# A change to a kernel

A Trainium2 kernel in Tile for eight cores. Each change is traced through the code before it is run; then its result is given, and at the end why.

## The inputs

From the reference program:

~~~python
kernel_name = 'mk_seq_preln_d1_jaxref_r8_4b14d4'
_drawn_inputs = setup_float32
def setup_float32(seed: int=0):
    np.random.seed(seed)
    _w = jnp.asarray
    def _L0_attn_setup():
        import jax, jax.numpy as jnp
        import numpy as np
        HEADS = 16
        def _fm(t):
            return jax.nn.elu(t) + 1.0
        key = jax.random.key(0)
        ks = jax.random.split(key, 9)
        B, N, D = (4, 1024, 128)
        s = 1.0 / np.sqrt(D)
        return {'x': jax.random.normal(ks[0], (B, N, D), dtype=jnp.float32), 'wq': jax.random.normal(ks[1], (D, D), dtype=jnp.float32) * s, 'bq': jnp.zeros((D,), dtype=jnp.float32), 'wk': jax.random.normal(ks[2], (D, D), dtype=jnp.float32) * s, 'bk': jnp.zeros((D,), dtype=jnp.float32), 'wv': jax.random.normal(ks[3], (D, D), dtype=jnp.float32) * s, 'bv': jnp.zeros((D,), dtype=jnp.float32), 'wo': jax.random.normal(ks[4], (D, D), dtype=jnp.float32) * s, 'bo': jnp.zeros((D,), dtype=jnp.float32)}
    _L0_attn_in = _L0_attn_setup()
    def _L0_ffn_setup():
        import jax, jax.numpy as jnp
        import numpy as np
        B, S, D, E, F = (2, 256, 128, 8, 512)
        key = jax.random.key(0)
        ks = jax.random.split(key, 4)
        return {'hidden_states': jax.random.normal(ks[0], (B, S, D), dtype=jnp.float32), 'Wr': jax.random.normal(ks[1], (D, E), dtype=jnp.float32) * (1.0 / np.sqrt(D)), 'W1': jax.random.normal(ks[2], (E, D, F), dtype=jnp.float32) * (1.0 / np.sqrt(D)), 'b1': jnp.zeros((E, F), dtype=jnp.float32), 'W2': jax.random.normal(ks[3], (E, F, D), dtype=jnp.float32) * (1.0 / np.sqrt(F)), 'b2': jnp.zeros((E, D), dtype=jnp.float32)}
    _L0_ffn_in = _L0_ffn_setup()
    _d = {'L0_attn_x': _L0_attn_in['x'], 'L0_attn_wq': _L0_attn_in['wq'], 'L0_attn_bq': _L0_attn_in['bq'], 'L0_attn_wk': _L0_attn_in['wk'], 'L0_attn_bk': _L0_attn_in['bk'], 'L0_attn_wv': _L0_attn_in['wv'], 'L0_attn_bv': _L0_attn_in['bv'], 'L0_attn_wo': _L0_attn_in['wo'], 'L0_attn_bo': _L0_attn_in['bo'], 'L0_ffn_Wr': _L0_ffn_in['Wr'], 'L0_ffn_W1': _L0_ffn_in['W1'], 'L0_ffn_b1': _L0_ffn_in['b1'], 'L0_ffn_W2': _L0_ffn_in['W2'], 'L0_ffn_b2': _L0_ffn_in['b2']}
    _x0 = _d['L0_attn_x']
    _d['L0_attn_x'] = jax.random.normal(jax.random.fold_in(jax.random.key(0), 1), (4, 512, 128), dtype=_x0.dtype)
    del _x0
    return _d
def setup_float32(seed=0):
    import zlib
    import numpy as np
    out = dict(_drawn_inputs(seed))
    spreads = {'L0_attn_bq': (0.0, 2.0),
     'L0_attn_bk': (0.0, 2.0),
     'L0_attn_bv': (0.0, 0.1),
     'L0_attn_bo': (0.0, 0.1),
     'L0_ffn_b1': (0.0, 0.314),
     'L0_ffn_b2': (0.0, 0.1)}
    factors = {}
    for name, (base, spread) in spreads.items():
        noise = np.random.default_rng([zlib.crc32(name.encode()), seed]).standard_normal(out[name].shape)
        drawn = base * np.exp(spread * noise) if base else spread * noise
        out[name] = jnp.asarray(drawn.astype(out[name].dtype))
    for name, factor in factors.items():
        out[name] = (out[name] * factor).astype(out[name].dtype)
    return out
def setup_inputs():
    return {k: jnp.asarray(v).astype(jnp.bfloat16) for k, v in setup_float32(0).items()}
~~~

## The kernel

This version passes the check below.

~~~python
from concourse import bass, libnrt, mybir
F32 = mybir.dt.float32
BF = mybir.dt.bfloat16
U32 = mybir.dt.uint32
I32 = mybir.dt.int32
ACT = mybir.ActivationFunctionType
ALU = mybir.AluOpType
AX = mybir.AxisListType
ENG = mybir.EngineType
CAP = 64
def input_shard_spec():
    return {"L0_attn_x": (("core_a", "core_b"), None, None)}
def kernel(tc, ins, outs):
    nc = tc.nc
    out = outs[0]
    W = {k.replace("L0_attn_", "").replace("L0_ffn_", ""): v[tuple(slice(None) for _ in v.shape)] for k, v in ins.items()}
    V, S, T, G, Y = nc.vector, nc.scalar, nc.tensor, nc.gpsimd, nc.sync
    with tc.sbuf_pool(name="sb", bufs=1) as sb, tc.psum_pool(name="ps", bufs=1) as ps:
        def st(shape, dt=BF, name=None):
            return sb.tile(shape, dt, name=name, tag=name)
        def bank(b, shape, name, dt=F32):
            return ps.tile(shape, dt, name=name, tag=f"b{b}")
        with tc.manual_schedule(engines={ENG.PE, ENG.Activation, ENG.DVE, ENG.Pool, ENG.SP}):
            body(tc, nc, W, V, S, T, G, Y, st, bank, out)
def body(tc, nc, W, V, S, T, G, Y, st, bank, out):
    xa = st([128, 4, 128], name="xa")
    wkvq = st([128, 384], name="wkvq")
    wr = st([128, 8], name="wr")
    wo = st([128, 128], name="wo")
    bo = st([128, 1], name="bo")
    w1 = st([128, 8, 512], name="w1")
    w2 = st([128, 8, 512], name="w2")
    bkq = st([128, 256], name="bkq")
    b1 = st([128, 512], name="b1")
    b2 = st([128, 128], name="b2")
    BO = st([128, 264], name="BO")
    row = st([128, 2, 8], name="row")
    vb1 = st([128, 256], name="vb1")
    Y.dma_start(out=xa[:], in_=W["x"][0].rearrange("(p j) d -> p j d", j=4))
    S.dma_start(out=wkvq[:, 0:128], in_=W["wk"])
    ones = st([128, 128], name="ones")
    eights = st([128, 128], name="eights")
    V.memset(ones[:], 1.0)
    V.memset(bkq[:], 0.0)
    V.memset(bkq[0:2, :], 1.0)
    ones4 = ones[:].unsqueeze(1).broadcast_to([128, 4, 128])
    Y.dma_start(out=bkq[0:1, 0:128], in_=W["bk"].unsqueeze(0))
    S.dma_start(out=wkvq[:, 128:256], in_=W["wv"])
    S.preload_act_table_set("natural_log_exp_and_others")
    Y.dma_start(out=wkvq[:, 256:384], in_=W["wq"])
    Y.dma_start(out=bkq[0:1, 128:256], in_=W["bq"].unsqueeze(0))
    Y.dma_start(out=wo[:], in_=W["wo"])
    Y.dma_start(out=wr[:], in_=W["Wr"])
    Y.dma_start(out=w1[:], in_=W["W1"].rearrange("e d f -> d e f"))
    Y.dma_start(out=w2[:], in_=W["W2"].rearrange("e (p c) d -> p e (c d)", c=4))
    epsc = st([128, 1], F32, name="epsc")
    epsz = st([128, 1], F32, name="epsz")
    neg1 = st([128, 1], F32, name="neg1")
    V.memset(epsc[:], 1e-5)
    V.memset(neg1[:], -1.0)
    V.memset(epsz[:], 1e-6)
    CW = st([128, 272], name="CW")
    C, ident = CW[:, 0:128], CW[:, 128:256]
    G.affine_select(ident, ones[:], [[-1, 128]], ALU.is_equal, 0.0, base=0, channel_multiplier=1)
    G.dma_start(out=vb1[:, 0:128], in_=W["bv"].unsqueeze(0).broadcast_to([128, 128]))
    G.dma_start(out=bo[:], in_=W["bo"].unsqueeze(1))
    hpl = G.partition_id() % 2
    G.memset(vb1[:, 128:256], 1.0)
    bm = st([128, 128], name="bm")
    bmt = st([128, 128], name="bmt")
    G.affine_select(bmt[:].rearrange("p (a b) -> p a b", b=8), ones[:].rearrange("p (a b) -> p a b", b=8),
                    [[-8, 16], [0, 8]], ALU.is_ge, 0.0, base=0, channel_multiplier=1)
    G.affine_select(bm[:].rearrange("p (a b) -> p a b", b=8), bmt[:].rearrange("p (a b) -> p a b", b=8),
                    [[8, 16], [0, 8]], ALU.is_ge, 0.0, base=7, channel_multiplier=-1)
    every = [st([128, 8, 128], name=f"every{t}") for t in range(2)]
    V.tensor_scalar(C, ident, 1.0 / 128, None, ALU.subtract)
    V.memset(eights[:], 8.0)
    for t in range(2):
        V.memset(every[t][:], 0.0)
    def spin(b, n, k=4):
        warm = bank(b, [128, 512], f"warm{nc.next_id()}")
        for _ in range(n):
            T.matmul(warm[:, 0:128 * k], ones[:], ones4[:, 0:k, :], start=True, stop=True)
    pT = [bank((1, 5)[g], [128, 2, 128], f"pT{g}", BF) for g in range(2)]
    pcwk = bank(0, [128, 128], "pcwk")
    pbk = bank(2, [128, 128], "pbk")
    pcwv = bank(6, [128, 256], "pcwv")
    wc = st([128, 384], name="wc")
    bk1 = st([128, 128], F32, name="bk1")
    stt = st([128, 4, 6], F32, name="stt")
    mv = st([128, 4, 2], F32, name="mv")
    lnv = st([128, 4], F32, name="lnv")
    rs = st([128, 4], F32, name="rs")
    rso = st([128, 2], name="rso")
    xT = st([128, 4, 128], name="xT")
    xoT = st([128, 2, 128], name="xoT")
    u1 = st([128, 4, 128], F32, name="u1")
    ek = st([128, 4, 128], name="ek")
    kf = st([128, 4, 128], name="kf")
    vs = st([128, 4, 128], name="vs")
    spin(7, 4, 4)
    spin(7, 1, 3)
    for j in range(2):
        T.transpose(pT[0][:, j, :], xa[:, j, :], ident)
    T.matmul(pcwk[:], C, wkvq[:, 0:128], start=True, stop=True)
    for j in range(2):
        T.transpose(pT[1][:, j, :], xa[:, 2 + j, :], ident)
    T.matmul(pbk[:], ones[:], bkq[:, 0:128], start=True, stop=True)
    spin(7, 1, 1)
    for j in range(2):
        V.bn_stats(stt[:, j, :], xa[:, j, :])
    for j in range(2):
        V.bn_aggr(mv[:, j, :], stt[:, j, :])
    V.tensor_copy(xT[:, 0:2, :], pT[0][:])
    S.copy(wc[:, 0:128], pcwk[:])
    S.activation(lnv[:, 0:2], mv[:, 0:2, 1], ACT.Ln, bias=epsc[:], scale=1.0)
    S.copy(bk1[:], pbk[:])
    S.activation(rs[:, 0:2], lnv[:, 0:2], ACT.Exp, scale=-0.5)
    S.copy(xT[:, 2:4, :], pT[1][:])
    for j in range(2, 4):
        V.bn_stats(stt[:, j, :], xa[:, j, :])
    for j in range(2, 4):
        V.bn_aggr(mv[:, j, :], stt[:, j, :])
    S.activation(lnv[:, 2:4], mv[:, 2:4, 1], ACT.Ln, bias=epsc[:], scale=1.0)
    S.activation(rs[:, 2:4], lnv[:, 2:4], ACT.Exp, scale=-0.5)
    pkk = [bank((3, 4)[g], [128, 2, 128], f"pkk{g}") for g in range(2)]
    pv = [bank((0, 2)[g], [128, 2, 128], f"pv{g}") for g in range(2)]
    pwT = bank(1, [128, 128], "pwT", BF)
    woT = st([128, 128], name="woT")
    for i in range(2):
        T.matmul(pkk[0][:, i, :], xT[:, i, :], wc[:, 0:128], start=True, stop=True)
    T.matmul(pcwv[:], C, wkvq[:, 128:384], start=True, stop=True)
    for i in range(2):
        T.matmul(pkk[1][:, i, :], xT[:, 2 + i, :], wc[:, 0:128], start=True, stop=True)
    T.transpose(pwT[:], wo[:], ident)
    G.tensor_copy(xoT[:], xT[:, bass.ds(hpl, 2, step=2), :])
    G.tensor_copy(rso[:], rs[:, bass.ds(hpl, 2, step=2)])
    def k_in(j):
        V.scalar_tensor_tensor(u1[:, j, :], pkk[j // 2][:, j % 2, :], rs[:, j:j + 1], bk1[:], ALU.mult, ALU.add)
    def k_exp(g):
        S.activation(ek[:, 2 * g:2 * g + 2, :], u1[:, 2 * g:2 * g + 2, :], ACT.Exp, bias=neg1[:], scale=1.0)
    def k_out(E, g):
        sl = slice(2 * g, 2 * g + 2)
        E.scalar_tensor_tensor(kf[:, sl, :], ek[:, sl, :], 1.0, u1[:, sl, :], ALU.min, ALU.max)
    k_in(0)
    k_in(1)
    V.tensor_copy(wc[:, 256:384], pcwv[:, 128:256])
    S.copy(wc[:, 128:256], pcwv[:, 0:128])
    k_exp(0)
    for j in range(4):
        T.matmul(pv[j // 2][:, j % 2, :], xT[:, j, :], wc[:, 128:256], start=True, stop=True)
    k_in(2)
    k_in(3)
    prs = bank(1, [128, 2, 128], "prs")
    V.tensor_copy(woT[:], pwT[:])
    for t in range(2):
        T.matmul(prs[:, t, :], rso[:, t:t + 1].broadcast_to([128, 128]), ident, start=True, stop=True)
    xnT = st([128, 2, 128], name="xnT")
    V.tensor_tensor(xnT[:], xoT[:], prs[:], ALU.mult)
    S.activation(vs[:, 0, :], pv[0][:, 0, :], ACT.Copy, scale=rs[:, 0:1])
    k_exp(1)
    V.tensor_scalar(vs[:, 1, :], pv[0][:, 1, :], rs[:, 1:2], None, ALU.mult)
    k_out(V, 0)
    S.activation(vs[:, 2, :], pv[1][:, 0, :], ACT.Copy, scale=rs[:, 2:3])
    S.activation(vs[:, 3, :], pv[1][:, 1, :], ACT.Copy, scale=rs[:, 3:4])
    pset = bank(6, [128, 8], "pset")
    T.matmul(pset[:], C, wr[:], start=True, stop=True)
    pq = bank(5, [128, 2, 128], "pq")
    T.matmul(pq[:], bkq[:, 128:256], ones4[:, 0:2, :], start=True, stop=False)
    T.matmul(pq[:], wc[:, 256:384], xnT[:], start=False, stop=True)
    V.tensor_copy(CW[:, 256:264], pset[:])
    k_out(V, 1)
    V.tensor_tensor(CW[:, 264:272], pset[:], CW[:, 256:264], ALU.subtract)
    eq_ = st([128, 2, 128], name="eq_")
    qT = st([128, 2, 128], name="qT")
    S.activation(eq_[:], pq[:], ACT.Exp, bias=neg1[:], scale=1.0)
    WO = st([128, 264], name="WO")
    G.memset(BO[:], 0.0)
    G.tensor_copy(WO[:, 128:256], wo[:])
    pk = bank(3, [128, 2, 128], "pk")
    for g in range(2):
        for j in (2 * g, 2 * g + 1):
            T.matmul(pk[:], kf[:, j, :], vb1[:], start=(j == 0), stop=False, skip_group_check=True)
            T.matmul(pk[:, 0, :], kf[:, j, :], vs[:, j, :], start=False, stop=(j == 3), skip_group_check=True)
    pset2 = bank(6, [128, 512], "pset2")
    T.matmul(pset2[0:1, 136:400], bo[:], CW[:, 0:264], start=True, stop=True)
    T.matmul(pset2[:, 0:128], woT[:], CW[:, 0:128], start=True, stop=True)
    T.matmul(pset2[:, 128:136], woT[:], CW[:, 256:264], start=True, stop=False)
    T.matmul(pset2[:, 128:136], woT[:], CW[:, 264:272], start=False, stop=True)
    V.scalar_tensor_tensor(qT[:], eq_[:], 1.0, pq[:], ALU.min, ALU.max)
    BD = st([128, 2, 128], name="BD")
    V.tensor_tensor(BD[:], pk[:], bm[:].unsqueeze(1).broadcast_to([128, 2, 128]), ALU.mult)
    S.copy(BO[0:1, :], pset2[0:1, 136:400])
    S.copy(WO[:, 0:128], pset2[:, 0:128])
    S.copy(WO[:, 256:264], pset2[:, 128:136])
    G.memset(b1[:], 0.0)
    G.dma_start(out=b1[0:8, :], in_=W["b1"])
    G.memset(b2[:], 0.0)
    G.dma_start(out=b2[0:8, :], in_=W["b2"])
    io8 = st([128, 2, 8], U32, name="io8")
    G.iota(io8[:], [[0, 2], [1, 8]], base=0, channel_multiplier=0)
    up = st([128, 128], name="up")
    G.affine_select(up[:], eights[:], [[1, 128]], ALU.is_gt, 0.0, base=0, channel_multiplier=-1)
    G.memset(row[:], 0.0)
    G.iota(row[0:1], [[0, 2], [1, 8]], base=-256, channel_multiplier=0, allow_small_or_imprecise_dtypes=True)
    ohs = st([128, 8, CAP], name="ohs")
    G.affine_select(ohs[:], ones[:, 0:CAP].unsqueeze(1).broadcast_to([128, 8, CAP]), [[1, 8], [0, CAP]], ALU.is_equal, 0.0,
                    base=0, channel_multiplier=-1)
    iosl = st([128, 8, CAP], name="iosl")
    G.iota(iosl[:], [[1, 8], [8, CAP]], base=-256, channel_multiplier=0, allow_small_or_imprecise_dtypes=True)
    iocol = st([128, 4], F32, name="iocol")
    G.iota(iocol[0:CAP, :], [[2, 4]], base=-256, channel_multiplier=8, allow_small_or_imprecise_dtypes=True)
    G.iota(iocol[CAP:128, :], [[2, 4]], base=-255, channel_multiplier=8, allow_small_or_imprecise_dtypes=True)
    p2 = bank(0, [128, 2, 256], "p2")
    pl = bank(6, [128, 2, 8], "pl")
    for t in range(2):
        T.matmul(p2[:, t, :], xoT[:, t, :], CW[:, 0:256], start=(t == 0), stop=False, skip_group_check=True)
    lz = st([128, 2, 128], F32, name="lz")
    zz = st([128, 2, 128], F32, name="zz")
    sc = st([128, 2, 128], name="sc")
    pdn = [bank((5, 1)[t], [128, 2, 128], f"pdn{t}") for t in range(2)]
    for t in range(2):
        T.matmul(pdn[t][:, 1, :], BD[:, 1, :], qT[:, t, :], start=True, stop=True)
        T.matmul(pdn[t][:, 0, :], BD[:, 0, :], qT[:, t, :], start=True, stop=True)
    for t in range(2):
        T.matmul(pl[:, t, :], xoT[:, t, :], CW[:, 256:264], start=(t == 0), stop=False, skip_group_check=True)
        T.matmul(pl[:, t, :], xoT[:, t, :], CW[:, 264:272], start=False, stop=False, skip_group_check=True)
    for t in range(2):
        T.matmul(p2[:, t, :], ones[:], BO[:, 0:256], start=False, stop=False, skip_group_check=True)
        T.matmul(pl[:, t, :], ones[:], BO[:, 256:264], start=False, stop=False, skip_group_check=True)
    spin(4, 1, 4)
    pcm = bank(7, [128, 24], "pcm")
    T.matmul(pcm[:, 0:16], ones[:], row[:].rearrange("p a b -> p (a b)"), start=True, stop=False, skip_group_check=True)
    for t in range(2):
        S.activation(lz[:, t, :], pdn[t][:, 1, :], ACT.Ln, bias=epsz[:], scale=1.0)
    for t in range(2):
        S.activation(zz[:, t, :], lz[:, t, :], ACT.Exp, scale=-1.0)
        V.tensor_tensor(sc[:, t, :], pdn[t][:, 0, :], zz[:, t, :], ALU.mult)
    for t in range(2):
        T.matmul(pl[:, t, :], sc[:, t, :], WO[:, 256:264], start=False, stop=True, skip_group_check=True)
        T.matmul(p2[:, t, :], sc[:, t, :], WO[:, 0:256], start=False, stop=True, skip_group_check=True)
    sq = st([128, 2, 128], name="sq")
    ssq = st([128, 2], F32, name="ssq")
    ln2 = st([128, 2], F32, name="ln2")
    rn2 = st([128, 2], F32, name="rn2")
    hr = st([128, 2], F32, name="hr")
    l8 = st([128, 2, 8], F32, name="l8")
    ix = st([128, 2, 8], U32, name="ix")
    eqn = st([128, 2, 8], name="eqn")
    dl = st([128, 2, 8], F32, name="dl")
    vj = st([128, 2, 8], F32, name="vj")
    v = st([128, 2], F32, name="v")
    vb = st([128, 2], name="vb")
    xn2 = st([128, 2, 128], name="xn2")
    x2s = st([128, 2, 128], F32, name="x2s")
    P = st([128, 2, 8, CAP], name="P")
    PT = st([128, 4, 2, 128], name="PT")
    spin(4, 3, 4)
    for t in range(2):
        S.activation(sq[:, t, :], p2[:, t, 0:128], ACT.Square, accum_out=ssq[:, t:t + 1])
    for t in range(2):
        V.max(l8[:, t, :], pl[:, t, :])
    for t in range(2):
        V.max_index(ix[:, t, :], l8[:, t, :], pl[:, t, :])
    V.tensor_tensor(eqn[:], io8[:], ix[:, :, 0:1].broadcast_to([128, 2, 8]), ALU.is_equal)
    T.matmul(pcm[:, 0:8], up[:], eqn[:, 0, :], start=False, stop=True, skip_group_check=True)
    T.matmul(pcm[:, 8:16], up[:], eqn[:, 1, :], start=False, stop=False, skip_group_check=True)
    T.matmul(pcm[:, 8:16], eights[:], eqn[:, 0, :], start=False, stop=True, skip_group_check=True)
    T.matmul(pcm[:, 16:24], eights[:], eqn[:, 0, :], start=False, stop=False, skip_group_check=True)
    T.matmul(pcm[:, 16:24], eights[:], eqn[:, 1, :], start=False, stop=True, skip_group_check=True)
    S.activation(ln2[:], ssq[:], ACT.Ln, bias=epsc[:], scale=1.0 / 128)
    S.activation(rn2[:], ln2[:], ACT.Exp, scale=-0.5)
    for t in range(2):
        S.activation(xn2[:, t, :], p2[:, t, 0:128], ACT.Copy, scale=rn2[:, t:t + 1])
    S.preload_act_table_set("gelu_and_others")
    for t in range(2):
        V.scalar_tensor_tensor(vj[:, t, :], pcm[:, 8 * t:8 * t + 8], 1.0, eqn[:, t, :], ALU.mult, ALU.mult, accum_out=v[:, t:t + 1])
    for t in range(2):
        V.tensor_scalar(P[:, t], iosl[:], v[:, t:t + 1], None, ALU.is_equal)
    G.tensor_copy(vb[:], v[:])
    pre = [bank(b, [128, 2, 4, CAP], f"pre{b}") for b in (4, 2, 3)]
    def hidden_bias(i, dst):
        for k in range(2):
            c = 2 * (i % 2) + k
            T.matmul(dst[:, k], b1[:, c::4], ohs[:, 4 * (i // 2):4 * (i // 2) + 4, :], start=(k == 0), stop=False, skip_group_check=True)
    def hidden(i, dst, src):
        for k in range(2):
            c = 2 * (i % 2) + k
            for j in range(4):
                e = 4 * (i // 2) + j
                T.matmul(dst[:, k, j, :], w1[:, e, c::4], src[:, e, :], start=False, stop=True, skip_group_check=True)
    def slot_bias(dst, firsts):
        for g in range(4):
            T.matmul(dst[g], ohs[:, 2 * g:2 * g + 2, :].rearrange("p a b -> p (a b)"), b2[:],
                     start=(g in firsts), stop=False, skip_group_check=True)
    def project(q, dst, src, c):
        for j in range(4):
            e = 4 * q + j
            T.matmul(dst[e // 2][CAP * (e % 2):CAP * (e % 2) + CAP, :], src[:, c, j, :], w2[:, e, 128 * c:128 * c + 128],
                     start=False, stop=(c == 3), skip_group_check=True)
    for i in range(3):
        hidden_bias(i, pre[i])
    pg = [bank((5, 1)[q], [128, 4, CAP], f"pg{q}") for q in range(2)]
    xe = st([128, 8, CAP], name="xe")
    for t in range(2):
        for q in range(2):
            T.matmul(pg[q][:], xn2[:, t, :], P[:, t, 4 * q:4 * q + 4, :], start=(t == 0), stop=(t == 1))
    pvr = bank(7, [128, 2, 128], "pvr")
    cm = st([128, 1], F32, name="cm")
    flag = st([1, 1], I32, name="flag")
    V.tensor_reduce(cm[:], pcm[:, 16:24], AX.X, ALU.max)
    V.tensor_scalar(hr[:], rn2[:], 0.5, None, ALU.mult)
    V.tensor_copy(flag[:], cm[0:1, :])
    for t in range(2):
        V.tensor_scalar(dl[:, t, :], pl[:, t, :], l8[:, t, 0:1], hr[:, t:t + 1], ALU.subtract, ALU.mult)
    for q in range(2):
        V.tensor_copy(xe[:, 4 * q:4 * q + 4, :], pg[q][:])
    pre.append(bank(6, [128, 2, 4, CAP], "pre6"))
    hidden_bias(3, pre[3])
    for t in range(2):
        T.matmul(pvr[:, t, :], vb[:, t:t + 1].broadcast_to([128, 128]), ident, start=True, stop=True)
    th = st([128, 2, 8], F32, name="th")
    S.activation(th[:], dl[:], ACT.Tanh)
    fv = nc.values_load(flag[0:1, 0:1], min_val=0, max_val=8 * 256)
    h = [st([128, 4, 4, CAP], name=f"h{q}") for q in range(2)]
    osb = st([128, 4, 128], name="osb")
    poA = bank(5, [128, 2, 128], "poA")
    poB = [bank((1, 4)[g], [128, 128], f"poB{g}") for g in range(2)]
    po = [poA[:, 0, :], poA[:, 1, :], poB[0][:], poB[1][:]]
    for i in range(4):
        hidden(i, pre[i], xe)
        if i < 3:
            S.activation(h[i // 2][:, 2 * (i % 2):2 * (i % 2) + 2], pre[i][:], ACT.Gelu)
    for k in range(2):
        S.activation(h[1][:, 2 + k], pre[3][:, k], ACT.Gelu)
    slot_bias(po, (0, 2, 3))
    for c in range(4):
        project(0, po, h[0], c)
    es = st([128, 2], F32, name="es")
    ta = st([128, 2, 8], F32, name="ta")
    tb = st([128, 2, 8], F32, name="tb")
    pmx = st([128, 2], F32, name="pmx")
    vr = st([128, 2, 128], name="vr")
    def match(g, dst, codes):
        V.tensor_scalar(dst[:, g], codes[:], iocol[:, g:g + 1], None, ALU.is_equal)
    V.tensor_copy(vr[:], pvr[:])
    V.tensor_scalar(ta[:], th[:], -1.0, 1.0, ALU.mult, ALU.add)
    match(0, PT, vr)
    V.reciprocal(ta[:], ta[:])
    match(1, PT, vr)
    V.scalar_tensor_tensor(tb[:], th[:], 1.0, ta[:], ALU.add, ALU.mult)
    match(2, PT, vr)
    V.tensor_reduce(es[:], tb[:], AX.X, ALU.add)
    match(3, PT, vr)
    V.reciprocal(pmx[:], es[:])
    V.tensor_copy(x2s[:], p2[:, :, 128:256])
    V.tensor_copy(osb[:, 0:2, :], poA[:])
    y = st([128, 2, 128], name="y")
    yp = [bank((0, 7)[t], [128, 128], f"yp{t}") for t in range(2)]
    def combine(q, dst, tokens, slots):
        for t in range(2):
            for g in (2 * q, 2 * q + 1):
                T.matmul(dst[t][:], tokens[:, g, t, :], slots[:, g, :], start=(g == 0), stop=(g == 3))
    for c in range(4):
        project(1, po, h[1], c)
    combine(0, yp, PT, osb)
    S.copy(osb[:, 3, :], po[3])
    vq = st([128, 2], F32, name="vq")
    vlo = st([128, 2], F32, name="vlo")
    vqb = st([128, 2], name="vqb")
    def more():
        V.tensor_scalar(vq[:], vq[:], -8.0 * CAP, None, ALU.add)
        V.tensor_scalar(vlo[:], vq[:], -256.0, -2048.0, ALU.is_lt, ALU.mult)
        V.tensor_tensor(vqb[:], vq[:], vlo[:], ALU.add)
        for t in range(2):
            V.tensor_scalar(P[:, t], iosl[:], vq[:, t:t + 1], None, ALU.is_equal)
        xe2 = st([128, 8, CAP], name="xe2")
        pg2 = bank(2, [128, 8, CAP], "pg2")
        for t in range(2):
            T.matmul(pg2[:], xn2[:, t, :], P[:, t], start=(t == 0), stop=(t == 1))
        V.tensor_copy(xe2[:], pg2[:])
        h2 = [st([128, 4, 4, CAP], name=f"h2{q}") for q in range(2)]
        for i in range(4):
            pr = bank((3, 6)[i % 2], [128, 2, 4, CAP], f"pr{i}")
            hidden_bias(i, pr)
            hidden(i, pr, xe2)
            S.activation(h2[i // 2][:, 2 * (i % 2):2 * (i % 2) + 2], pr[:], ACT.Gelu)
        PT2 = st([128, 4, 2, 128], name="PT2")
        vr2 = st([128, 2, 128], name="vr2")
        pv2 = bank(2, [128, 2, 128], "pv2")
        for t in range(2):
            T.matmul(pv2[:, t, :], vqb[:, t:t + 1].broadcast_to([128, 128]), ident, start=True, stop=True)
        V.tensor_copy(vr2[:], pv2[:])
        for g in range(4):
            match(g, PT2, vr2)
        po2 = bank(3, [128, 4, 128], "po2")
        pos = [po2[:, g, :] for g in range(4)]
        slot_bias(pos, (0,))
        for q in range(2):
            for c in range(4):
                project(q, pos, h2[q], c)
        osb2 = st([128, 4, 128], name="osb2")
        V.tensor_copy(osb2[:], po2[:])
        yp2 = [bank((2, 6)[t], [128, 128], f"yp2{t}") for t in range(2)]
        for q in range(2):
            combine(q, yp2, PT2, osb2)
        for t in range(2):
            V.scalar_tensor_tensor(x2s[:, t, :], yp2[t][:], pmx[:, t:t + 1], x2s[:, t, :], ALU.mult, ALU.add)
    with tc.If(fv > 8 * CAP):
        V.tensor_copy(vq[:], v[:])
        with tc.For_i(1, (fv + (8 * CAP - 1)) // (8 * CAP), 1):
            more()
    V.tensor_copy(osb[:, 2, :], po[2])
    combine(1, yp, PT, osb)
    for t in range(2):
        V.scalar_tensor_tensor(y[:, t, :], yp[t][:], pmx[:, t:t + 1], x2s[:, t, :], ALU.mult, ALU.add)
    with tc.collective(replica_groups=[list(range(8))], shared_outs=[every[0][:], every[1][:]], sems=2) as cc:
        for arm in tc.SwitchCoreId([ENG.Pool]):
            r = arm.logical % 8
            root = libnrt.PhysicalAddress.from_phys(
                libnrt.logical_to_physical_core_id(arm.logical - r, arm.node_id_4), node_id=arm.node_id_4)
            mask = libnrt.get_dma_mask_from_physical(arm.pa.phys, root.phys)
            for t in range(2):
                cc.remote_dma(every[t][:, r, :], y[:, t, :], remote_sem=cc.sems[t], pid=root.pnc,
                              routing_id=root.rid, dma_engine_mask=mask)
            if r == 0:
                for t in range(2):
                    cc.wait_inc(cc.sems[t], 96, acquire=[every[t][:]])
    for t in range(2):
        Y.dma_start(out=out.rearrange("b (p t h) d -> t p b (h d)", h=2, t=2)[t],
                    in_=every[t][:].rearrange("p (b h) d -> p b (h d)", h=2))
~~~

## The check

Each version is built for the chip and then run in the instruction-level simulator with its race detector on. The run must end, and the outputs must be finite and agree with the reference within bounds. A version can fail by a data race, a semaphore race, a deadlock, NaN or inf, wrong values, a read of memory that it has not written, or a refusal by the build. The simulator fills memory that was never written with NaN and refuses most reads of bytes that still belong to an earlier tile. Tile gives a tile its slot at its first write; tiles of one tag take their slots in the order in which the code first writes them, while other ready work may be reordered; a deadlock over slots is found when the kernel is built.

## Change 1, to the kernel above

~~~diff
--- before.py
+++ after.py
@@ -43,14 +43,18 @@
     V.memset(ones[:], 1.0)
     V.memset(bkq[:], 0.0)
     V.memset(bkq[0:2, :], 1.0)
+    V.memset(b1[:], 0.0)
+    V.memset(b2[:], 0.0)
     ones4 = ones[:].unsqueeze(1).broadcast_to([128, 4, 128])
     Y.dma_start(out=bkq[0:1, 0:128], in_=W["bk"].unsqueeze(0))
-    S.dma_start(out=wkvq[:, 128:256], in_=W["wv"])
+    S.dma_start(out=wkvq[:, 256:384], in_=W["wq"])
     S.preload_act_table_set("natural_log_exp_and_others")
-    Y.dma_start(out=wkvq[:, 256:384], in_=W["wq"])
     Y.dma_start(out=bkq[0:1, 128:256], in_=W["bq"].unsqueeze(0))
     Y.dma_start(out=wo[:], in_=W["wo"])
     Y.dma_start(out=wr[:], in_=W["Wr"])
+    Y.dma_start(out=wkvq[:, 128:256], in_=W["wv"])
+    Y.dma_start(out=b1[0:8, :], in_=W["b1"])
+    Y.dma_start(out=b2[0:8, :], in_=W["b2"])
     Y.dma_start(out=w1[:], in_=W["W1"].rearrange("e d f -> d e f"))
     Y.dma_start(out=w2[:], in_=W["W2"].rearrange("e (p c) d -> p e (c d)", c=4))
     epsc = st([128, 1], F32, name="epsc")
@@ -72,11 +76,10 @@
                     [[-8, 16], [0, 8]], ALU.is_ge, 0.0, base=0, channel_multiplier=1)
     G.affine_select(bm[:].rearrange("p (a b) -> p a b", b=8), bmt[:].rearrange("p (a b) -> p a b", b=8),
                     [[8, 16], [0, 8]], ALU.is_ge, 0.0, base=7, channel_multiplier=-1)
+    G.memset(BO[:], 0.0)
     every = [st([128, 8, 128], name=f"every{t}") for t in range(2)]
     V.tensor_scalar(C, ident, 1.0 / 128, None, ALU.subtract)
     V.memset(eights[:], 8.0)
-    for t in range(2):
-        V.memset(every[t][:], 0.0)
     def spin(b, n, k=4):
         warm = bank(b, [128, 512], f"warm{nc.next_id()}")
         for _ in range(n):
@@ -93,30 +96,29 @@
     rs = st([128, 4], F32, name="rs")
     rso = st([128, 2], name="rso")
     xT = st([128, 4, 128], name="xT")
+    xs = st([128, 4, 128], name="xs")
     xoT = st([128, 2, 128], name="xoT")
     u1 = st([128, 4, 128], F32, name="u1")
     ek = st([128, 4, 128], name="ek")
     kf = st([128, 4, 128], name="kf")
-    vs = st([128, 4, 128], name="vs")
-    spin(7, 4, 4)
-    spin(7, 1, 3)
+    spin(7, 5, 4)
     for j in range(2):
         T.transpose(pT[0][:, j, :], xa[:, j, :], ident)
     T.matmul(pcwk[:], C, wkvq[:, 0:128], start=True, stop=True)
     for j in range(2):
         T.transpose(pT[1][:, j, :], xa[:, 2 + j, :], ident)
     T.matmul(pbk[:], ones[:], bkq[:, 0:128], start=True, stop=True)
-    spin(7, 1, 1)
+    spin(7, 1, 2)
     for j in range(2):
         V.bn_stats(stt[:, j, :], xa[:, j, :])
     for j in range(2):
         V.bn_aggr(mv[:, j, :], stt[:, j, :])
-    V.tensor_copy(xT[:, 0:2, :], pT[0][:])
+    for g in range(2):
+        V.tensor_copy(xT[:, 2 * g:2 * g + 2, :], pT[g][:])
     S.copy(wc[:, 0:128], pcwk[:])
     S.activation(lnv[:, 0:2], mv[:, 0:2, 1], ACT.Ln, bias=epsc[:], scale=1.0)
     S.copy(bk1[:], pbk[:])
     S.activation(rs[:, 0:2], lnv[:, 0:2], ACT.Exp, scale=-0.5)
-    S.copy(xT[:, 2:4, :], pT[1][:])
     for j in range(2, 4):
         V.bn_stats(stt[:, j, :], xa[:, j, :])
     for j in range(2, 4):
@@ -124,17 +126,16 @@
     S.activation(lnv[:, 2:4], mv[:, 2:4, 1], ACT.Ln, bias=epsc[:], scale=1.0)
     S.activation(rs[:, 2:4], lnv[:, 2:4], ACT.Exp, scale=-0.5)
     pkk = [bank((3, 4)[g], [128, 2, 128], f"pkk{g}") for g in range(2)]
-    pv = [bank((0, 2)[g], [128, 2, 128], f"pv{g}") for g in range(2)]
-    pwT = bank(1, [128, 128], "pwT", BF)
-    woT = st([128, 128], name="woT")
     for i in range(2):
         T.matmul(pkk[0][:, i, :], xT[:, i, :], wc[:, 0:128], start=True, stop=True)
-    T.matmul(pcwv[:], C, wkvq[:, 128:384], start=True, stop=True)
     for i in range(2):
         T.matmul(pkk[1][:, i, :], xT[:, 2 + i, :], wc[:, 0:128], start=True, stop=True)
-    T.transpose(pwT[:], wo[:], ident)
+    T.matmul(pcwv[:, 128:256], C, wkvq[:, 256:384], start=True, stop=True)
+    spin(7, 1, 4)
     G.tensor_copy(xoT[:], xT[:, bass.ds(hpl, 2, step=2), :])
     G.tensor_copy(rso[:], rs[:, bass.ds(hpl, 2, step=2)])
+    for j in range(4):
+        G.tensor_scalar(xs[:, j, :], xa[:, j, :], rs[:, j:j + 1], None, ALU.mult)
     def k_in(j):
         V.scalar_tensor_tensor(u1[:, j, :], pkk[j // 2][:, j % 2, :], rs[:, j:j + 1], bk1[:], ALU.mult, ALU.add)
     def k_exp(g):
@@ -142,67 +143,43 @@
     def k_out(E, g):
         sl = slice(2 * g, 2 * g + 2)
         E.scalar_tensor_tensor(kf[:, sl, :], ek[:, sl, :], 1.0, u1[:, sl, :], ALU.min, ALU.max)
-    k_in(0)
-    k_in(1)
-    V.tensor_copy(wc[:, 256:384], pcwv[:, 128:256])
-    S.copy(wc[:, 128:256], pcwv[:, 0:128])
+    for j in range(4):
+        k_in(j)
+    S.copy(wc[:, 256:384], pcwv[:, 128:256])
     k_exp(0)
-    for j in range(4):
-        T.matmul(pv[j // 2][:, j % 2, :], xT[:, j, :], wc[:, 128:256], start=True, stop=True)
-    k_in(2)
-    k_in(3)
+    k_exp(1)
     prs = bank(1, [128, 2, 128], "prs")
-    V.tensor_copy(woT[:], pwT[:])
-    for t in range(2):
-        T.matmul(prs[:, t, :], rso[:, t:t + 1].broadcast_to([128, 128]), ident, start=True, stop=True)
+    pwT = bank(0, [128, 128], "pwT", BF)
+    woT = st([128, 128], name="woT")
+    pset = bank(2, [128, 8], "pset")
     xnT = st([128, 2, 128], name="xnT")
-    V.tensor_tensor(xnT[:], xoT[:], prs[:], ALU.mult)
-    S.activation(vs[:, 0, :], pv[0][:, 0, :], ACT.Copy, scale=rs[:, 0:1])
-    k_exp(1)
-    V.tensor_scalar(vs[:, 1, :], pv[0][:, 1, :], rs[:, 1:2], None, ALU.mult)
-    k_out(V, 0)
-    S.activation(vs[:, 2, :], pv[1][:, 0, :], ACT.Copy, scale=rs[:, 2:3])
-    S.activation(vs[:, 3, :], pv[1][:, 1, :], ACT.Copy, scale=rs[:, 3:4])
-    pset = bank(6, [128, 8], "pset")
-    T.matmul(pset[:], C, wr[:], start=True, stop=True)
     pq = bank(5, [128, 2, 128], "pq")
-    T.matmul(pq[:], bkq[:, 128:256], ones4[:, 0:2, :], start=True, stop=False)
-    T.matmul(pq[:], wc[:, 256:384], xnT[:], start=False, stop=True)
-    V.tensor_copy(CW[:, 256:264], pset[:])
-    k_out(V, 1)
-    V.tensor_tensor(CW[:, 264:272], pset[:], CW[:, 256:264], ALU.subtract)
     eq_ = st([128, 2, 128], name="eq_")
     qT = st([128, 2, 128], name="qT")
+    WO = st([128, 264], name="WO")
+    for t in range(2):
+        T.matmul(prs[:, t, :], rso[:, t:t + 1].broadcast_to([128, 128]), ident, start=True, stop=True)
+    T.matmul(pq[:], bkq[:, 128:256], ones4[:, 0:2, :], start=True, stop=False)
+    T.matmul(pset[:], C, wr[:], start=True, stop=True)
+    T.transpose(pwT[:], wo[:], ident)
+    V.tensor_tensor(xnT[:], xoT[:], prs[:], ALU.mult)
+    T.matmul(pcwv[:, 0:128], C, wkvq[:, 128:256], start=True, stop=True)
+    T.matmul(pq[:], wc[:, 256:384], xnT[:], start=False, stop=True)
+    k_out(V, 0)
+    S.copy(woT[:], pwT[:])
+    S.copy(wc[:, 128:256], pcwv[:, 0:128])
     S.activation(eq_[:], pq[:], ACT.Exp, bias=neg1[:], scale=1.0)
-    WO = st([128, 264], name="WO")
-    G.memset(BO[:], 0.0)
+    k_out(V, 1)
+    V.tensor_copy(CW[:, 256:264], pset[:])
+    V.tensor_tensor(CW[:, 264:272], pset[:], CW[:, 256:264], ALU.subtract)
+    V.scalar_tensor_tensor(qT[:], eq_[:], 1.0, pq[:], ALU.min, ALU.max)
     G.tensor_copy(WO[:, 128:256], wo[:])
-    pk = bank(3, [128, 2, 128], "pk")
-    for g in range(2):
-        for j in (2 * g, 2 * g + 1):
-            T.matmul(pk[:], kf[:, j, :], vb1[:], start=(j == 0), stop=False, skip_group_check=True)
-            T.matmul(pk[:, 0, :], kf[:, j, :], vs[:, j, :], start=False, stop=(j == 3), skip_group_check=True)
-    pset2 = bank(6, [128, 512], "pset2")
-    T.matmul(pset2[0:1, 136:400], bo[:], CW[:, 0:264], start=True, stop=True)
-    T.matmul(pset2[:, 0:128], woT[:], CW[:, 0:128], start=True, stop=True)
-    T.matmul(pset2[:, 128:136], woT[:], CW[:, 256:264], start=True, stop=False)
-    T.matmul(pset2[:, 128:136], woT[:], CW[:, 264:272], start=False, stop=True)
-    V.scalar_tensor_tensor(qT[:], eq_[:], 1.0, pq[:], ALU.min, ALU.max)
-    BD = st([128, 2, 128], name="BD")
-    V.tensor_tensor(BD[:], pk[:], bm[:].unsqueeze(1).broadcast_to([128, 2, 128]), ALU.mult)
-    S.copy(BO[0:1, :], pset2[0:1, 136:400])
-    S.copy(WO[:, 0:128], pset2[:, 0:128])
-    S.copy(WO[:, 256:264], pset2[:, 128:136])
-    G.memset(b1[:], 0.0)
-    G.dma_start(out=b1[0:8, :], in_=W["b1"])
-    G.memset(b2[:], 0.0)
-    G.dma_start(out=b2[0:8, :], in_=W["b2"])
+    G.memset(row[:], 0.0)
+    G.iota(row[0:1], [[0, 2], [1, 8]], base=-256, channel_multiplier=0, allow_small_or_imprecise_dtypes=True)
     io8 = st([128, 2, 8], U32, name="io8")
     G.iota(io8[:], [[0, 2], [1, 8]], base=0, channel_multiplier=0)
     up = st([128, 128], name="up")
     G.affine_select(up[:], eights[:], [[1, 128]], ALU.is_gt, 0.0, base=0, channel_multiplier=-1)
-    G.memset(row[:], 0.0)
-    G.iota(row[0:1], [[0, 2], [1, 8]], base=-256, channel_multiplier=0, allow_small_or_imprecise_dtypes=True)
     ohs = st([128, 8, CAP], name="ohs")
     G.affine_select(ohs[:], ones[:, 0:CAP].unsqueeze(1).broadcast_to([128, 8, CAP]), [[1, 8], [0, CAP]], ALU.is_equal, 0.0,
                     base=0, channel_multiplier=-1)
@@ -211,31 +188,58 @@
     iocol = st([128, 4], F32, name="iocol")
     G.iota(iocol[0:CAP, :], [[2, 4]], base=-256, channel_multiplier=8, allow_small_or_imprecise_dtypes=True)
     G.iota(iocol[CAP:128, :], [[2, 4]], base=-255, channel_multiplier=8, allow_small_or_imprecise_dtypes=True)
+    pM = bank(7, [128, 128], "pM")
+    pk0 = bank(4, [128, 128], "pk0")
+    pk1 = bank(3, [128, 128], "pk1")
+    MT = st([128, 128], name="MT")
+    BD = st([128, 2, 128], name="BD")
+    for j in range(4):
+        T.matmul(pM[:], xs[:, j, :], kf[:, j, :], start=(j == 0), stop=(j == 3))
+        if j == 1:
+            for i in range(2):
+                T.matmul(pk1[:], kf[:, i, :], vb1[:, 128:256], start=(i == 0), stop=False)
+    for i in range(2, 4):
+        T.matmul(pk1[:], kf[:, i, :], vb1[:, 128:256], start=False, stop=(i == 3))
+    for i in range(4):
+        T.matmul(pk0[:], kf[:, i, :], vb1[:, 0:128], start=(i == 0), stop=False)
+    S.copy(MT[:], pM[:])
+    V.tensor_tensor(BD[:, 1, :], pk1[:], bm[:], ALU.mult)
+    T.matmul(pk0[:], MT[:], wc[:, 128:256], start=False, stop=True)
+    V.tensor_tensor(BD[:, 0, :], pk0[:], bm[:], ALU.mult)
     p2 = bank(0, [128, 2, 256], "p2")
     pl = bank(6, [128, 2, 8], "pl")
-    for t in range(2):
-        T.matmul(p2[:, t, :], xoT[:, t, :], CW[:, 0:256], start=(t == 0), stop=False, skip_group_check=True)
     lz = st([128, 2, 128], F32, name="lz")
     zz = st([128, 2, 128], F32, name="zz")
     sc = st([128, 2, 128], name="sc")
-    pdn = [bank((5, 1)[t], [128, 2, 128], f"pdn{t}") for t in range(2)]
-    for t in range(2):
-        T.matmul(pdn[t][:, 1, :], BD[:, 1, :], qT[:, t, :], start=True, stop=True)
-        T.matmul(pdn[t][:, 0, :], BD[:, 0, :], qT[:, t, :], start=True, stop=True)
+    pset2 = bank(2, [128, 512], "pset2")
+    T.matmul(pset2[0:1, 136:400], bo[:], CW[:, 0:264], start=True, stop=True)
+    T.matmul(pset2[:, 0:128], woT[:], CW[:, 0:128], start=True, stop=True)
+    T.matmul(pset2[:, 128:136], woT[:], CW[:, 256:264], start=True, stop=False)
+    T.matmul(pset2[:, 128:136], woT[:], CW[:, 264:272], start=False, stop=True)
+    pden = bank(5, [128, 2, 128], "pden")
+    pnum = bank(1, [128, 2, 128], "pnum")
+    for t in range(2):
+        T.matmul(pden[:, t, :], BD[:, 1, :], qT[:, t, :], start=True, stop=True)
+    for t in range(2):
+        T.matmul(p2[:, t, :], xoT[:, t, :], CW[:, 0:256], start=(t == 0), stop=False, skip_group_check=True)
+    for t in range(2):
+        T.matmul(pnum[:, t, :], BD[:, 0, :], qT[:, t, :], start=True, stop=True)
+    S.copy(BO[0:1, :], pset2[0:1, 136:400])
+    S.copy(WO[:, 0:128], pset2[:, 0:128])
+    S.copy(WO[:, 256:264], pset2[:, 128:136])
+    for t in range(2):
+        S.activation(lz[:, t, :], pden[:, t, :], ACT.Ln, bias=epsz[:], scale=1.0)
+        S.activation(zz[:, t, :], lz[:, t, :], ACT.Exp, scale=-1.0)
     for t in range(2):
         T.matmul(pl[:, t, :], xoT[:, t, :], CW[:, 256:264], start=(t == 0), stop=False, skip_group_check=True)
         T.matmul(pl[:, t, :], xoT[:, t, :], CW[:, 264:272], start=False, stop=False, skip_group_check=True)
     for t in range(2):
         T.matmul(p2[:, t, :], ones[:], BO[:, 0:256], start=False, stop=False, skip_group_check=True)
         T.matmul(pl[:, t, :], ones[:], BO[:, 256:264], start=False, stop=False, skip_group_check=True)
-    spin(4, 1, 4)
     pcm = bank(7, [128, 24], "pcm")
     T.matmul(pcm[:, 0:16], ones[:], row[:].rearrange("p a b -> p (a b)"), start=True, stop=False, skip_group_check=True)
     for t in range(2):
-        S.activation(lz[:, t, :], pdn[t][:, 1, :], ACT.Ln, bias=epsz[:], scale=1.0)
-    for t in range(2):
-        S.activation(zz[:, t, :], lz[:, t, :], ACT.Exp, scale=-1.0)
-        V.tensor_tensor(sc[:, t, :], pdn[t][:, 0, :], zz[:, t, :], ALU.mult)
+        V.tensor_tensor(sc[:, t, :], pnum[:, t, :], zz[:, t, :], ALU.mult)
     for t in range(2):
         T.matmul(pl[:, t, :], sc[:, t, :], WO[:, 256:264], start=False, stop=True, skip_group_check=True)
         T.matmul(p2[:, t, :], sc[:, t, :], WO[:, 0:256], start=False, stop=True, skip_group_check=True)
@@ -251,11 +255,11 @@
     vj = st([128, 2, 8], F32, name="vj")
     v = st([128, 2], F32, name="v")
     vb = st([128, 2], name="vb")
-    xn2 = st([128, 2, 128], name="xn2")
+    x2c = st([128, 2, 128], name="x2c")
     x2s = st([128, 2, 128], F32, name="x2s")
     P = st([128, 2, 8, CAP], name="P")
     PT = st([128, 4, 2, 128], name="PT")
-    spin(4, 3, 4)
+    spin(4, 2, 4)
     for t in range(2):
         S.activation(sq[:, t, :], p2[:, t, 0:128], ACT.Square, accum_out=ssq[:, t:t + 1])
     for t in range(2):
@@ -268,15 +272,14 @@
     T.matmul(pcm[:, 8:16], eights[:], eqn[:, 0, :], start=False, stop=True, skip_group_check=True)
     T.matmul(pcm[:, 16:24], eights[:], eqn[:, 0, :], start=False, stop=False, skip_group_check=True)
     T.matmul(pcm[:, 16:24], eights[:], eqn[:, 1, :], start=False, stop=True, skip_group_check=True)
+    S.copy(x2c[:], p2[:, :, 0:128])
     S.activation(ln2[:], ssq[:], ACT.Ln, bias=epsc[:], scale=1.0 / 128)
     S.activation(rn2[:], ln2[:], ACT.Exp, scale=-0.5)
-    for t in range(2):
-        S.activation(xn2[:, t, :], p2[:, t, 0:128], ACT.Copy, scale=rn2[:, t:t + 1])
     S.preload_act_table_set("gelu_and_others")
     for t in range(2):
         V.scalar_tensor_tensor(vj[:, t, :], pcm[:, 8 * t:8 * t + 8], 1.0, eqn[:, t, :], ALU.mult, ALU.mult, accum_out=v[:, t:t + 1])
     for t in range(2):
-        V.tensor_scalar(P[:, t], iosl[:], v[:, t:t + 1], None, ALU.is_equal)
+        V.tensor_scalar(P[:, t], iosl[:], v[:, t:t + 1], rn2[:, t:t + 1], ALU.is_equal, ALU.mult)
     G.tensor_copy(vb[:], v[:])
     pre = [bank(b, [128, 2, 4, CAP], f"pre{b}") for b in (4, 2, 3)]
     def hidden_bias(i, dst):
@@ -304,30 +307,42 @@
     xe = st([128, 8, CAP], name="xe")
     for t in range(2):
         for q in range(2):
-            T.matmul(pg[q][:], xn2[:, t, :], P[:, t, 4 * q:4 * q + 4, :], start=(t == 0), stop=(t == 1))
+            T.matmul(pg[q][:], x2c[:, t, :], P[:, t, 4 * q:4 * q + 4, :], start=(t == 0), stop=(t == 1))
     pvr = bank(7, [128, 2, 128], "pvr")
     cm = st([128, 1], F32, name="cm")
     flag = st([1, 1], I32, name="flag")
+    ALLE = (ENG.PE, ENG.Activation, ENG.DVE, ENG.Pool, ENG.SP)
+    regs = nc.alloc_registers("passes", engines=ALLE)
+    reg = {r.engine: r for r in regs}
+    def load_flag(e):
+        nc.reg_load(reg[e], flag[0:1, 0:1])
     V.tensor_reduce(cm[:], pcm[:, 16:24], AX.X, ALU.max)
     V.tensor_scalar(hr[:], rn2[:], 0.5, None, ALU.mult)
     V.tensor_copy(flag[:], cm[0:1, :])
-    for t in range(2):
+    def gate_arg(t):
         V.tensor_scalar(dl[:, t, :], pl[:, t, :], l8[:, t, 0:1], hr[:, t:t + 1], ALU.subtract, ALU.mult)
-    for q in range(2):
-        V.tensor_copy(xe[:, 4 * q:4 * q + 4, :], pg[q][:])
+    gate_arg(0)
+    V.tensor_copy(xe[:, 0:4, :], pg[0][:])
+    S.copy(xe[:, 4:8, :], pg[1][:])
+    gate_arg(1)
+    load_flag(ENG.DVE)
+    load_flag(ENG.Pool)
+    load_flag(ENG.SP)
     pre.append(bank(6, [128, 2, 4, CAP], "pre6"))
-    hidden_bias(3, pre[3])
     for t in range(2):
         T.matmul(pvr[:, t, :], vb[:, t:t + 1].broadcast_to([128, 128]), ident, start=True, stop=True)
     th = st([128, 2, 8], F32, name="th")
     S.activation(th[:], dl[:], ACT.Tanh)
-    fv = nc.values_load(flag[0:1, 0:1], min_val=0, max_val=8 * 256)
+    for t in range(2):
+        G.memset(every[t][:], 0.0)
     h = [st([128, 4, 4, CAP], name=f"h{q}") for q in range(2)]
     osb = st([128, 4, 128], name="osb")
     poA = bank(5, [128, 2, 128], "poA")
     poB = [bank((1, 4)[g], [128, 128], f"poB{g}") for g in range(2)]
     po = [poA[:, 0, :], poA[:, 1, :], poB[0][:], poB[1][:]]
     for i in range(4):
+        if i == 3:
+            hidden_bias(3, pre[3])
         hidden(i, pre[i], xe)
         if i < 3:
             S.activation(h[i // 2][:, 2 * (i % 2):2 * (i % 2) + 2], pre[i][:], ACT.Gelu)
@@ -365,6 +380,11 @@
         project(1, po, h[1], c)
     combine(0, yp, PT, osb)
     S.copy(osb[:, 3, :], po[3])
+    V.tensor_copy(osb[:, 2, :], po[2])
+    combine(1, yp, PT, osb)
+    load_flag(ENG.PE)
+    load_flag(ENG.Activation)
+    fv = nc.snap(regs, min_val=0, max_val=8 * 256)
     vq = st([128, 2], F32, name="vq")
     vlo = st([128, 2], F32, name="vlo")
     vqb = st([128, 2], name="vqb")
@@ -373,11 +393,11 @@
         V.tensor_scalar(vlo[:], vq[:], -256.0, -2048.0, ALU.is_lt, ALU.mult)
         V.tensor_tensor(vqb[:], vq[:], vlo[:], ALU.add)
         for t in range(2):
-            V.tensor_scalar(P[:, t], iosl[:], vq[:, t:t + 1], None, ALU.is_equal)
+            V.tensor_scalar(P[:, t], iosl[:], vq[:, t:t + 1], rn2[:, t:t + 1], ALU.is_equal, ALU.mult)
         xe2 = st([128, 8, CAP], name="xe2")
         pg2 = bank(2, [128, 8, CAP], "pg2")
         for t in range(2):
-            T.matmul(pg2[:], xn2[:, t, :], P[:, t], start=(t == 0), stop=(t == 1))
+            T.matmul(pg2[:], x2c[:, t, :], P[:, t], start=(t == 0), stop=(t == 1))
         V.tensor_copy(xe2[:], pg2[:])
         h2 = [st([128, 4, 4, CAP], name=f"h2{q}") for q in range(2)]
         for i in range(4):
@@ -410,8 +430,6 @@
         V.tensor_copy(vq[:], v[:])
         with tc.For_i(1, (fv + (8 * CAP - 1)) // (8 * CAP), 1):
             more()
-    V.tensor_copy(osb[:, 2, :], po[2])
-    combine(1, yp, PT, osb)
     for t in range(2):
         V.scalar_tensor_tensor(y[:, t, :], yp[t][:], pmx[:, t:t + 1], x2s[:, t, :], ALU.mult, ALU.add)
     with tc.collective(replica_groups=[list(range(8))], shared_outs=[every[0][:], every[1][:]], sems=2) as cc:
~~~

### Trace

1. The diff, in its order.
 - Setup: `V.memset` of `b1` and `b2` moves from Pool to the front. The `wq` load moves to S, `wv` to Y, and the `b1`/`b2` loads to Y.
 - `G.memset(BO[:], 0.0)` moves early; the V memsets of `every` leave.
 - A new SBUF tile `xs` appears; `vs` leaves. The spins in bank 7 change length.
 - Both `xT` copies go to V. `pv` (banks 0, 2) leaves. `pcwv` is written in two halves. Pool writes `xs`.
 - All four `k_in` are grouped. `pwT` goes to bank 0, `pset` to bank 2. `prs`, `pq`, `qT` and `CW` are reordered.
 - `pk` (bank 3) becomes `pM` (7), `pk0` (4), `pk1` (3), with a new `MT`. `pset2` goes to bank 2.
 - `pdn` becomes `pden` (5) and `pnum` (1).
 - `xn2` becomes `x2c`, and `P` takes the factor `rn2`, in `more` too.
 - `values_load` becomes registers, five `reg_load`s and a `snap`. `xe[:, 4:8]` is copied by S. `hidden_bias(3)` moves into the loop. Pool clears `every`.
 - `osb[:, 2]` and `combine(1, ...)` move before the `If`.

2. Setup loads. `b1` is cleared on V, then `Y.dma_start(out=b1[0:8, :])` writes rows 0 to 7. The two overlap, and Tile orders a write after a write by its semaphores. V's memset waits for nothing. `wkvq` still receives three disjoint 128-column blocks: `wk` 0:128, `wv` 128:256, `wq` 256:384. Closed.

3. `BO` is cleared before `S.copy(BO[0:1, :], pset2[0:1, 136:400])`, and its readers `T.matmul(p2[:, t, :], ones[:], BO[:, 0:256], ...)` come after that copy. Rows 1 to 127 are zero, so `ones` sums row 0 alone. Closed.

4. The algebra of `pM`. Does it reproduce the removed `kf`ᵀ`vs`? Formerly `vs_j = rs_j * (x_j Wv')`, with `Wv' = C wv` held in `wc[:, 128:256]`. Now `xs_j = rs_j * x_j` from `xa[:, j, :]`, and a matmul gives `lhsT.T @ rhs`, so `pM = sum_j xs_jᵀ kf_j`, of shape [d, c]. `T.matmul(pk0[:], MT[:], wc[:, 128:256], ...)` gives `MTᵀ Wv' = sum kf_jᵀ xs_j Wv'`. The token order agrees, because `kf[:, j]` comes from `xT[:, j]`, the transpose of the same `xa[:, j]`. The `bv` term enters by `kf[:, i, :]` against `vb1[:, 0:128]`, and the denominator by the ones in `vb1[:, 128:256]`. `MT` is rounded to bf16, as `vs` was, so the error is of similar size. Closed.

5. Accumulation bits. `pk1` starts at i=0, and i=1 follows, both inside the `pM` loop at j=1; i=2 and 3 come later. `pM` is in bank 7, `pk1` in bank 3, `pk0` in bank 4. The Trainium skill's PSUM page says a starting matmul clears bits over its own 2 KiB bank and written quadrants only, so no group clears another. `pq` (bank 5) stays open across `pset` (2), `pwT` (0) and `pcwv` (6), with no clash. In `pden`, `pnum` and `prs` each column block is one complete matmul, so a second start costs nothing. `p2` and `pl` start at t=0 alone, and t=1 finds cleared bits and overwrites. Closed.

6. `pcwv` halves. `S.copy(wc[:, 256:384], pcwv[:, 128:256])` reads the bank that `T.matmul(pcwv[:, 0:128], ...)` later writes. The copy comes first in code, and Tile serializes two engines within one bank of a tensor. The bytes read are not those rewritten, so both orders would also hold the right data. Closed.

7. Tag order, each predecessor's last reader against the next first write.
 - Bank 0: `pcwk` (S copy), `pwT` (S copy to `woT`), `p2` (`x2s` on V), `yp0`.
 - Bank 1: `pT0` (V), `prs` (`xnT`), `pnum` (`sc`), `pg1` (S copy), `poB0`.
 - Bank 2: `pbk` (`bk1`), `pset` (the two `CW` writes), `pset2` (three S copies), `pre2`.
 - Bank 3: `pkk0`, `pk1` (`BD` 1), `pre3`.
 - Bank 4: `pkk1`, `pk0` (`BD` 0), the spin, `pre4`, `poB1`.
 - Bank 5: `pT1`, `pq` (`eq_`, `qT`), `pden` (`lz`), `pg0`, `poA`.
 - Bank 6: `pcwv`, `pl` (`gate_arg(1)`), `pre6`.
 - Bank 7: spins, `pM` (`MT`), `pcm` (`cm`), `pvr` (`vr`), `yp1`.
 In each, the last reader stands before the next first write in the code.

8. Is there a cycle between engine queues? T in the middle: `pq` bias, `pset`, `pwT`, `pcwv` v, `pq` q, `pM`/`pk1`, `pk0`, the `MT` product, `pset2`, `pden`. S: `woT`, `wc` v, `eq_`, `MT`, `BO`, `WO`, `lz`. V: `xnT`, `k_out` 0, `k_out` 1, `CW`, `qT`, `BD` 1, `BD` 0, `sc`. T's `pq` q waits for `xnT` and the earlier `wc` copy; `eq_` waits for that; `qT` waits for `eq_`; `MT` waits for `pM`, which waits for `kf` and Pool's `xs`. Pool's `xs` waits for `rs`, made by S before any of these. Every edge points backward in the text, so no cycle forms.

9. Is `G.tensor_scalar(xs..., xa, rs[:, j:j + 1], None, ALU.mult)` legal? All operands are SBUF and the scalar is a [128, 1] fp32. The Trainium skill forbids Pool PSUM, and none is used here. Its reads cross no cores, since each partition uses its own `rs`. Closed.

10. `P` with two scalars: `v` and `rn2` are both F32, satisfying the rule on the Trainium skill's VectorE page that two pointer scalars share a dtype. `rn2` is written by S before V's `P`. `xe = sum x2c * rn2` over selected tokens equals the old `xn2` gather, apart from rounding. `more` multiplies by the same `rn2` and uses `x2c`. The scatter `PT` is separate and unscaled. Closed.

11. `xe` halves: V copies `pg[0]`, S copies `pg[1]`, in separate banks. `hidden(0)` reads experts 0 to 3 and `hidden(2)` experts 4 to 7; both copies stand earlier. `th` waits for `gate_arg(1)`, which waits for nothing on S after `rn2`. `hidden_bias(3)` at i=3 is the first write of `pre6`, with start at k=0 before `hidden(3, ...)`. Closed.

12. Registers. `flag` is written by `V.tensor_copy(flag[:], cm[0:1, :])` before any `load_flag`. Each of the five engines in `ALLE` gets exactly one `reg_load`: DVE, Pool, SP early, PE and Activation late. All precede `nc.snap(regs, ...)`, and no register is rewritten after. The builder's code for `reg_load` is not printed; each call reads a tile through an ordinary slice of it, the form that Tile tracks.

13. `combine(1)` before the `If`. `yp` lies in banks 0 and 7, while `more` uses 2, 3 and 6. `osb[:, 2]` is now copied from `po[2]` after `project(1, ...)` and before its reader, `osb[:, 3]` likewise. g runs 0, 1, then 2, 3, with start at 0 and stop at 3. The final V line reads `yp` and the possibly updated `x2s`. Closed.

14. `every`. Could Pool's late memset overwrite a peer's remote write? The memset precedes `tc.collective(... shared_outs=[every[0][:], every[1][:]] ...)` in code and in Pool's own order. The collective's ready signals, for which peers wait, come after local accesses to the shared tiles. Semaphore counts (`96`) are untouched. Nothing between reads `every`. The collective's internals are not printed.

15. Remaining names: no use of `vs`, `pv`, `pk`, `pdn` or `xn2` survives. `xs` replaces `vs` and `x2c` replaces `xn2` at equal size; `MT` adds 256 bytes per partition.

16. No fault was found. The riskiest new access is the late clearing of `every` against remote writes, closed by `shared_outs` naming both tiles after the memset; next is the hand-made register load, closed by the five loads before `snap`. The forecast is a pass, with the residual doubt in those two places.

Verdict before the run: it passes the check (chance of passing: 83 in 100).

### Result

The version passed the check.

## Why change 1 passed

A near version read memory that it had not written, or went out of bounds:

~~~text
concourse.bass_interp.WorkerFailure: Worker process crashed during simulation: 1 (exit code 1), 2 (exit code 1), 3 (exit code 1), 4 (exit code 1), 5 (exit code 1), 6 (exit code 1), 7 (exit code 1), 8 (exit code 1)
Worker 1 raised RuntimeError: Attempt to read data for sbuf tensor row_113 (id: 17) accessed memory that's uninitialized
(The other workers' errors are in this exception's `raised`, and on stderr.)
~~~

From that version to this one:

~~~diff
--- before.py
+++ after.py
@@ -174,4 +174,19 @@
     V.tensor_tensor(CW[:, 264:272], pset[:], CW[:, 256:264], ALU.subtract)
     V.scalar_tensor_tensor(qT[:], eq_[:], 1.0, pq[:], ALU.min, ALU.max)
+    G.tensor_copy(WO[:, 128:256], wo[:])
+    G.memset(row[:], 0.0)
+    G.iota(row[0:1], [[0, 2], [1, 8]], base=-256, channel_multiplier=0, allow_small_or_imprecise_dtypes=True)
+    io8 = st([128, 2, 8], U32, name="io8")
+    G.iota(io8[:], [[0, 2], [1, 8]], base=0, channel_multiplier=0)
+    up = st([128, 128], name="up")
+    G.affine_select(up[:], eights[:], [[1, 128]], ALU.is_gt, 0.0, base=0, channel_multiplier=-1)
+    ohs = st([128, 8, CAP], name="ohs")
+    G.affine_select(ohs[:], ones[:, 0:CAP].unsqueeze(1).broadcast_to([128, 8, CAP]), [[1, 8], [0, CAP]], ALU.is_equal, 0.0,
+                    base=0, channel_multiplier=-1)
+    iosl = st([128, 8, CAP], name="iosl")
+    G.iota(iosl[:], [[1, 8], [8, CAP]], base=-256, channel_multiplier=0, allow_small_or_imprecise_dtypes=True)
+    iocol = st([128, 4], F32, name="iocol")
+    G.iota(iocol[0:CAP, :], [[2, 4]], base=-256, channel_multiplier=8, allow_small_or_imprecise_dtypes=True)
+    G.iota(iocol[CAP:128, :], [[2, 4]], base=-255, channel_multiplier=8, allow_small_or_imprecise_dtypes=True)
     pM = bank(7, [128, 128], "pM")
     pk0 = bank(4, [128, 128], "pk0")
@@ -229,19 +244,4 @@
         T.matmul(pl[:, t, :], sc[:, t, :], WO[:, 256:264], start=False, stop=True, skip_group_check=True)
         T.matmul(p2[:, t, :], sc[:, t, :], WO[:, 0:256], start=False, stop=True, skip_group_check=True)
-    G.tensor_copy(WO[:, 128:256], wo[:])
-    G.memset(row[:], 0.0)
-    G.iota(row[0:1], [[0, 2], [1, 8]], base=-256, channel_multiplier=0, allow_small_or_imprecise_dtypes=True)
-    io8 = st([128, 2, 8], U32, name="io8")
-    G.iota(io8[:], [[0, 2], [1, 8]], base=0, channel_multiplier=0)
-    up = st([128, 128], name="up")
-    G.affine_select(up[:], eights[:], [[1, 128]], ALU.is_gt, 0.0, base=0, channel_multiplier=-1)
-    ohs = st([128, 8, CAP], name="ohs")
-    G.affine_select(ohs[:], ones[:, 0:CAP].unsqueeze(1).broadcast_to([128, 8, CAP]), [[1, 8], [0, CAP]], ALU.is_equal, 0.0,
-                    base=0, channel_multiplier=-1)
-    iosl = st([128, 8, CAP], name="iosl")
-    G.iota(iosl[:], [[1, 8], [8, CAP]], base=-256, channel_multiplier=0, allow_small_or_imprecise_dtypes=True)
-    iocol = st([128, 4], F32, name="iocol")
-    G.iota(iocol[0:CAP, :], [[2, 4]], base=-256, channel_multiplier=8, allow_small_or_imprecise_dtypes=True)
-    G.iota(iocol[CAP:128, :], [[2, 4]], base=-255, channel_multiplier=8, allow_small_or_imprecise_dtypes=True)
     sq = st([128, 2, 128], name="sq")
     ssq = st([128, 2], F32, name="ssq")
~~~

The easiest break is a reader written above its writer. `T.matmul(pcm[:, 0:16], ones[:], row[:]...` reads all 128 partitions of `row`. Its writers are `G.memset(row[:], 0.0)` and `G.iota(row[0:1], ...)`; here both stand right after `G.tensor_copy(WO[:, 128:256], wo[:])`, above `pM`, so the matmul is traced after them and gets a semaphore wait on Pool.

In the near version the same Pool block stands below the last `p2` matmuls. The `pcm` matmul is then traced while `row` has no writer, so it takes no wait; the later memset becomes a write after a read and must itself wait for the matmul. The read of unwritten bytes is therefore certain, and the message names `row_113`. The block there also put the `WO[:, 128:256]` copy below `T.matmul(p2[:, t, :], sc[:, t, :], WO[:, 0:256], ...)`, a second read before write that comes later on the tensor queue and that the message does not reach.

The deciding rule is that dependencies follow the order of the traced lines: the language's access history for tiles states it, and the message bears it out. `up`, `io8`, `ohs`, `iosl` and `iocol` are first read further down and were safe in both versions.

On a chip. No chip run of this version is shown, and a pass in the simulator leaves that open.

The trace in hindsight. The forecast was right. The trace put writers above readers in step 3 for `BO` and in step 8 for the queues, and in step 7 each bank's last reader above the next first write; steps 4 and 5 checked the algebra and the accumulation bits instead. The trace never followed `row` or `WO[:, 128:256]` to a reader: step 1 omits the moved `row` lines, and no later step names them, so the place where the near version broke stayed unchecked. The result settles, for the simulator only, the open doubts of step 12 (the printed lines do not show what `reg_load` and `snap` do) and step 14 (the collective's ready signals, whose internals are left out). Both were rested on left-out code, and step 14 guessed at the signals' placement.

To carry over. When a change moves a block of constant-building Pool instructions, or moves their readers upward, find the first reader of every tile in the block, slices such as `WO[:, 128:256]` included, and check that it still stands below the write in the code.
